# A change to a kernel

A Trainium2 kernel in raw Bass. Each change is traced through the code before it is run; then its result is given, and at the end why.

## The inputs

From the reference program:

~~~python
kernel_name = 'mk_decoder_postln_d2_seqx_r8_98fb0b'
~~~

The reference program's inputs, by name, type and shape:

~~~text
x: float32 [8, 128, 512]
ctx_4096: float32 [8, 128, 512]
mask_1x1xSxS2_ff0: float32 [1, 1, 128, 128]
L0_attn_w_down: float32 [128, 512]
L0_attn_b_down: float32 [128]
L0_attn_w_up: float32 [512, 128]
L0_attn_b_up: float32 [512]
L0_attn_gate1: float32 []
L0_attn_hy_in_w: float32 [552, 128]
L0_attn_hy_conv_w: float32 [288, 1, 7]
L0_attn_hy_conv_b: float32 [288]
L0_attn_hy_dt_bias: float32 [4]
L0_attn_hy_A_log: float32 [4]
L0_attn_hy_D: float32 [4]
L0_attn_hy_fcD_w: float32 [4, 256]
L0_attn_hy_norm_w: float32 [256]
L0_attn_hy_out_w: float32 [128, 256]
L0_xattn_Wq: float32 [1536, 512]
L0_xattn_Wk: float32 [384, 512]
L0_xattn_Wv: float32 [384, 512]
L0_xattn_Wo: float32 [512, 1536]
L0_ffn_gate_w: int32 [512, 1792]
L0_ffn_gate_z: int32 [4, 1792]
L0_ffn_gate_s: float32 [4, 1792]
L0_ffn_up_w: int32 [512, 1792]
L0_ffn_up_z: int32 [4, 1792]
L0_ffn_up_s: float32 [4, 1792]
L0_ffn_down_w: int32 [1792, 512]
L0_ffn_down_z: int32 [14, 512]
L0_ffn_down_s: float32 [14, 512]
L1_attn_w_qkv: float32 [1536, 512]
L1_attn_b_qkv: float32 [1536]
L1_attn_w_out: float32 [512, 512]
L1_attn_b_out: float32 [512]
L1_xattn_Wq: float32 [4096, 512]
L1_xattn_Wk: float32 [1024, 512]
L1_xattn_Wv: float32 [1024, 512]
L1_xattn_Wo: float32 [512, 4096]
L1_xattn_q_norm_w: float32 [128]
L1_xattn_k_norm_w: float32 [128]
L1_ffn_W: float32 [512, 512]
L1_ffn_b: float32 [512]
L1_ffn_A: float32 [8, 16, 512]
L1_ffn_B: float32 [8, 512, 16]
L1_ffn_router_W: float32 [8, 512]
L1_ffn_router_b: float32 [8]
~~~

## The kernel

This version passes the check below. Parts that the changes do not touch are left out, as marked.

~~~python
import itertools
import math
from contextlib import ExitStack
import numpy as np
import concourse.bass as bass
from concourse import mybir
from concourse.alu_op_type import AluOpType as ALU
FP32 = mybir.dt.float32
F32R = mybir.dt.float32r
INT32 = mybir.dt.int32
ACT = mybir.ActivationFunctionType
AX = mybir.AxisListType.X
P = 128
B, S, D = 8, 128, 512
KC = D // P
TOK = B * S
HALF = 512
# ... lines 18 to 34 left out
class Late:
    def __init__(self, sb, pb):
# ... lines 37 to 39 left out
        self.o_hi, self.o_lo = (sb("late_" + n, [P, 2, KC, D], F32R) for n in ("o_hi", "o_lo"))
        self.r_w, self.r_b = sb("late_r_w", [P, KC, B]), sb("late_r_b", [B, B])
        self.raw_o = sb("late_raw_o", [P, KC, D])
        self.bias = self.raw_o[:, 1, :]
class Chain:
    def __init__(self, eng, sem, per=0, turn=0):
        self.eng, self.sem, self.base, self.n, self.per = eng, sem, turn * per, 0, per
# ... lines 47 to 95 left out
def norm_scalar(act, m, s):
    for b in range(B):
        act.wait_ge(s["turned"], b + 1)
        act.activation(m.xT_hi[:, :, b * P:(b + 1) * P], m.norm_bank[b % 2][:, :].rearrange("p (c n) -> p c n", c=KC),
                       ACT.Copy).then_inc(s["hi"], 1)
# ... lines 101 to 108 left out
def hydra_stage(nc, m, io, sem):
    with ExitStack() as ctx:
# ... lines 111 to 160 left out
        s = {n: sem("hy_" + n) for n in (
# ... lines 162 to 164 left out
            "u_tr", "u", "mixed", "up_mm", "xres", "resid", "c_hi", "c_lo")}
        def token(t):
            return slice(t * P, (t + 1) * P)
        with nc.Block() as block:
            @block.sync
            def _(sp_):
# ... lines 171 to 183 left out
                sp_.wait_ge(s["c_lo"], KC)
# ... lines 185 to 190 left out
            def _(pool):
# ... lines 192 to 213 left out
                for c in range(KC):
                    pool.wait_ge(s["c_hi"], c + 1)
                    pool.tensor_tensor(m.cT_lo[:, c, :], xT0[:, c, :], raw(m.cT_hi[:, c, :]), ALU.subtract).then_inc(s["c_lo"], 1)
# ... lines 217 to 220 left out
            def _(pe):
# ... lines 222 to 253 left out
                def mixed_sum(i, t):
# ... lines 255 to 258 left out
                    for src in SUMMED:
                        last = pe.matmul(bank[2 + t % 2][:, 0:DIN], m.ident[:, :], prod[n % PRODS][:, src, :], start=src == 0, stop=src == L - 1)
# ... lines 261 to 326 left out
            def _(act):
# ... lines 328 to 330 left out
                def out_xsT(i, t):
                    act.wait_ge(s["xs_tr"], L * i + t + 1)
                    act.activation(xsT[:, :, token(t)], bank[t % 2][:, 0:DIN].rearrange("p (c n) -> p c n", c=2), ACT.Copy).then_inc(s["xs_T"], 1)
# ... lines 334 to 339 left out
                def out_yT(i, t):
# ... lines 341 to 343 left out
                    act.activation(yT[:, t % 2, :, :], bank[4 + t % 2][:, 0:DIN].rearrange("p (c n) -> p c n", c=2), ACT.Copy).then_inc(s["y_T"], 1)
                def out_rows(i, t):
# ... lines 346 to 350 left out
                    act.activation(u_tok[:, t % 2, :], bank[t % 2][:, 0:DM], ACT.Copy, scale=rms[:, t:t + 1]).then_inc(s["o_out"], 1)
                def out_uT(i, t):
                    act.wait_ge(s["u_tr"], L * i + t + 1)
                    act.activation(uT[:, token(t)], bank[t % 2][:, DM:2 * DM], ACT.Copy).then_inc(s["u"], 1)
                for h in range(2):
                    act.wait_ge(s["mid"], h + 1)
                    act.activation(x_mid[:, h * HALF:(h + 1) * HALF], bank[2 + h][:, :], ACT.Gelu, bias=b_down[:, :]).then_inc(s["mid_act"], 1)
# ... lines 358 to 361 left out
                for i in range(LAYERS):
                    for t in range(L):
                        act.wait_ge(s["z_mm"], L * i + t + 1)
                        act.activation(z_act[:, t, :], bank[t % 2][:, 0:DIN], ACT.Silu)
                        act.activation(dt_raw[:, t, :, :].rearrange("p a h -> p (a h)"), bank[t % 2][:, DIN:ZDT], ACT.Copy).then_inc(s["z_out"], 1)
                    act.wait_ge(s["sp_in"], i + 1)
                    act.activation(sp[1][:, :], sp[0][:, :], ACT.Exp).then_inc(s["sp_exp"], 1)
                    for t in range(L):
                        silu_xbc(i, t)
                        if i == 0 and 1 <= t <= KC:
                            act.wait_ge(ld["ctx"], 16)
                            act.activation(m.cT_hi[:, t - 1, :], xT0[:, t - 1, :], ACT.Copy).then_inc(s["c_hi"], 1)
# ... lines 374 to 523 left out
def cross0_stage(nc, m, io, sem):
    G, HD, Q = 4, 96, 4
    ROW, BLOCKS = 32, 3
    FEATS = G * HD
    KEYS = 2 * P
# ... lines 529 to 533 left out
    with ExitStack() as ctx:
# ... lines 535 to 549 left out
        qT = sb("qT", [P, 2, BLOCKS, 2 * P])
        prob = sb("prob", [P, 3, Q, KEYS])
        prT = sb("prT", [P, 2 * Q, P])
        peak, total, inv = (sb(n, [P, 3, Q]) for n in ("peak", "total", "inv"))
        score = pb("score", 4 * HALF)
        score4 = score[:, :].rearrange("p (r n) -> p r n", r=4)
        turn = pb("turn", 2 * HALF)
        pv, rows = pb("pv"), pb("rows")
        m.norm_bank = [pv, rows]
        s = {n: sem("xa0_" + n) for n in (
            "k_hi", "k_lo", "v_hi", "v_lo", "ld_q", "ld_o", "ld_next", "hi", "split_q", "split_o", "pre_mm", "pre_ev", "q_mm", "q",
            "score", "peak", "exp", "inv", "norm", "turn", "prT", "pv", "out_hi", "out_lo", "rows", "add")}
# ... lines 562 to 570 left out
        def blocks(w, c):
# ... lines 572 to 576 left out
        with nc.Block() as block_:
            @block_.sync
            def _(sp):
                src = io["wq0"].rearrange("(c p) (g i n) -> p c g i n", p=P, g=G, i=Q)
                out = io["wo0"].rearrange("(g i j f) n -> f g i j n", g=G, i=Q, j=BLOCKS)
                for i in range(Q):
# ... lines 583 to 586 left out
                    for g in range(G):
                        sp.dma_start(raw_q[:, :, g * HD:(g + 1) * HD], src[:, :, g, i, :]).then_inc(s["ld_q"], 16)
# ... lines 589 to 592 left out
                    for g in range(G):
                        sp.dma_start(raw_o[g * ROW:(g + 1) * ROW, :, :], out[:, g, i, :, :]).then_inc(s["ld_o"], 16)
# ... lines 595 to 600 left out
            def _(pool):
                def split(src, hi, lo, done, n):
                    one = m.ones[:, 0:1].unsqueeze(2).unsqueeze(2).to_broadcast(list(src.shape)) if len(src.shape) == 4 else \
                        bc(m.ones[:, 0:1], 2, [P, 1, src.shape[2]])
                    pool.tensor_tensor(hi, src, one, ALU.mult).then_inc(s["hi"], 1)
                    pool.wait_ge(s["hi"], n)
                    pool.tensor_tensor(lo, src, raw(hi), ALU.subtract).then_inc(done, 1)
                def split_q(i, c):
# ... lines 609 to 615 left out
                    split(mixed(raw_q, c), blocks(hi, c), blocks(lo, c), s["split_q"], (PIECES_Q + PIECES_O) * i + c + 1)
# ... lines 617 to 631 left out
                for t in range(STEPS):
# ... lines 633 to 635 left out
                    if t < UNITS:
                        pool.wait_ge(s["inv"], t + 1)
                        pool.tensor_tensor(prob[:, t % 3, :, :], prob[:, t % 3, :, :], bc(inv[:, t % 3, :], 2, [P, Q, KEYS]),
                                           ALU.mult).then_inc(s["norm"], 1)
# ... lines 640 to 646 left out
            def _(pe):
# ... lines 648 to 677 left out
                def item(n):
                    if n >= 4:
                        pe.wait_ge(s["pre_ev"], n - 3)
                    return score4[:, n % 4, :]
                idle_products(pe, m, turn[:, 0:P], 4)
# ... lines 683 to 697 left out
                def scores(u):
# ... lines 699 to 703 left out
                    if u:
                        pe.wait_ge(s["exp"], u)
                    for j in range(BLOCKS):
                        for r in range(G):
                            part = slice(r * ROW, (r + 1) * ROW)
                            last = pe.matmul(score4[:, r, 0:KEYS], qT[part, p % 2, j, (u % 2) * P:(u % 2 + 1) * P], kT[part, j, b, :],
                                             start=j == 0, stop=j == BLOCKS - 1)
                    last.then_inc(s["score"], 1)
                def turned(u):
                    pe.wait_ge(s["norm"], u + 1)
                    if u:
                        pe.wait_ge(s["prT"], u)
                    for r in range(G):
                        for k in range(2):
                            n = 2 * r + k
                            last = pe.transpose(turn[:, n * P:(n + 1) * P], prob[:, u % 3, r, k * P:(k + 1) * P], m.ident[:, :])
                    last.then_inc(s["turn"], 1)
                def values(u):
                    b = u % B
                    pe.wait_ge(s["prT"], u + 1)
# ... lines 724 to 727 left out
                    for j in range(BLOCKS):
                        for k in range(2):
                            for r in range(G):
                                f = r * HD + j * ROW
                                last = pe.matmul(pv[r * ROW:(r + 1) * ROW, j * P:(j + 1) * P], v[:, b, k, f:f + ROW], prT[:, 2 * r + k, :],
                                                 start=k == 0, stop=k == 1)
                    last.then_inc(s["pv"], 1)
# ... lines 735 to 748 left out
                def turn_batch(b):
                    u = UNITS - B + b
                    pe.wait_ge(s["out_lo"], min(u + 2, UNITS))
                    batch_turn(pe, m, n1, b, pv[:, :])
                for t in range(STEPS):
                    if t == 1:
                        idle_products(pe, m, turn[:, 0:P], 5)
# ... lines 756 to 759 left out
                    if t >= UNITS:
                        pe.wait_ge(s["exp"], UNITS)
                        idle_products(pe, m, score4[:, 0, 0:P], (6, 1, 5, 10)[t - UNITS])
# ... lines 763 to 778 left out
            def _(act):
                def evac(n):
                    if n < 2 * CTX_ITEMS:
                        act.wait_ge(s["pre_mm"], n + 1)
                    else:
                        act.wait_ge(s["q_mm"], n - 2 * CTX_ITEMS + 1)
                    return score4[:, n % 4, :]
                def evac_v(b, k, n):
                    act.activation(v[:, b, k, :], evac(n)[:, 0:FEATS], ACT.Copy).then_inc(s["pre_ev"], 1)
                def evac_k(x, k, n):
                    j, h = x // 2, x % 2
                    act.activation(kT[:, j, 4 * h:4 * h + 4, k * P:(k + 1) * P], evac(n).rearrange("p (b n) -> p b n", n=P),
                                   ACT.Copy).then_inc(s["pre_ev"], 1)
                def evac_q(f, src):
                    for n, j in enumerate(wide_blocks(f)):
                        last = act.activation(qT[:, f // 2 % 2, j, :], src[:, n * 2 * P:(n + 1) * 2 * P], ACT.Copy, scale=1.0 / math.sqrt(HD))
                    return last.then_inc(s["q"], 1)
                def high_first(b):
                    act.wait_ge(n0["turned"], b + 1)
                    act.activation(m.xT_hi[:, :, b * P:(b + 1) * P], m.norm_bank[b % 2][:, :].rearrange("p (c n) -> p c n", c=KC),
                                   ACT.Copy).then_inc(n0["hi"], 1)
                for c in range(KC):
                    act.activation(v_hi[:, c, :], raw_v[:, c, :], ACT.Copy).then_inc(s["v_hi"], 1)
                for c in range(KC):
                    act.activation(blocks(k_hi, c), mixed(raw_k, c), ACT.Copy).then_inc(s["k_hi"], 1)
                for b in range(B):
                    evac_v(b, 0, b)
# ... lines 806 to 810 left out
                for b in range(B):
                    evac_v(b, 1, CTX_ITEMS + b)
                for n in range(2 * BLOCKS):
                    evac_k(n, 1, CTX_ITEMS + B + n)
                for f in range(3):
                    evac_q(f, evac(2 * CTX_ITEMS + f))
                for t in range(STEPS):
                    u = t - 2
                    if 0 <= u < UNITS:
                        act.wait_ge(s["turn"], u + 1)
                        if u:
                            act.wait_ge(s["pv"], u)
                        act.activation(prT[:, :, :].rearrange("p h n -> p (h n)"), turn[:, :], ACT.Copy).then_inc(s["prT"], 1)
                    u = t - 4
                    if UNITS - B <= u < UNITS:
                        batch_high(act, m, n1, u % B, pv[:, :])
                    if t < UNITS:
                        act.wait_ge(s["peak"], t + 1)
                        if t >= 3:
                            act.wait_ge(s["turn"], t - 2)
                        for r in range(G):
                            last = act.activation(prob[:, t % 3, r, :], score4[:, r, 0:KEYS], ACT.Exp, bias=peak[:, t % 3, r:r + 1],
                                                  accum_out=total[:, t % 3, r:r + 1])
                        last.then_inc(s["exp"], 1)
                    u = t - 2
                    if 0 <= u < UNITS:
                        act.wait_ge(s["pv"], u + 1)
                        if u >= 2:
                            act.wait_ge(s["rows"], u - 1)
                        act.activation(out_hi[:, u % 2, :], pv[:, 0:BLOCKS * P], ACT.Copy).then_inc(s["out_hi"], 1)
                    f = t + 3
                    if f < FILLS:
                        act.wait_ge(s["q_mm"], f + 1)
                        evac_q(f, rows[:, :])
            @block_.vector
            def _(dve):
# ... lines 847 to 849 left out
                for c in range(KC):
                    dve.wait_ge(s["k_hi"], c + 1)
                    dve.tensor_tensor(blocks(k_lo, c), mixed(raw_k, c), raw(blocks(k_hi, c)), ALU.subtract).then_inc(s["k_lo"], 1)
                norm_vector(dve, m, n0)
                dve.wait_ge(n0["x"], B)
                for t in range(STEPS):
                    if t < UNITS:
                        dve.wait_ge(s["score"], t + 1)
                        if t >= 3:
                            dve.wait_ge(s["exp"], t - 2)
                        dve.tensor_reduce(peak[:, t % 3, :], score4[:, :, 0:KEYS], AX, ALU.max, negate=True).then_inc(s["peak"], 1)
                    u = t - 4
                    if UNITS - B <= u < UNITS:
                        batch_low(dve, m, n1, u % B, pv[:, :])
# ... lines 864 to 869 left out
                        dve.tensor_tensor(m.xtok[:, b, :], m.xtok[:, b, :], rows[:, :], ALU.add).then_inc(s["add"], 1)
# ... lines 871 to 873 left out
                    if t < UNITS:
                        dve.wait_ge(s["exp"], t + 1)
                        if t >= 3:
                            dve.wait_ge(s["norm"], t - 2)
                        dve.reciprocal(inv[:, t % 3, :], total[:, t % 3, :]).then_inc(s["inv"], 1)
                    u = t - 2
                    if 0 <= u < UNITS:
# ... lines 881 to 883 left out
                        dve.tensor_tensor(out_lo[:, u % 2, :], pv[:, 0:BLOCKS * P], raw(out_hi[:, u % 2, :]), ALU.subtract).then_inc(s["out_lo"], 1)
# ... lines 885 to 887 left out
def cross1_stage(nc, m, io, sem):
    G, HD, Q = 8, 128, 4
# ... lines 890 to 893 left out
    with ExitStack() as ctx:
# ... lines 895 to 899 left out
        q_hi, q_lo, kv_hi, kv_lo, o_hi, o_lo = m.late.q_hi, m.late.q_lo, m.late.kv_hi, m.late.kv_lo, m.late.o_hi, m.late.o_lo
# ... lines 901 to 904 left out
        qT = sb("qT", [P, Q, S])
# ... lines 906 to 908 left out
        peak, total, inv = (sb(n, [P, 2, Q]) for n in ("peak", "total", "inv"))
        out_hi, out_lo = (sb(n, [P, 2, Q, S], F32R) for n in ("out_hi", "out_lo"))
        qp, kvp, qt, score = m.late.bank
        kt, turn, mixed, rows = (pb(n) for n in ("kt", "turn", "mixed", "rows"))
        s = {n: sem("xa1_" + n) for n in (
            "ld_q", "ld_kv", "ld_o", "ld_c", "kv0_hi", "q0_hi", "kv0_lo", "q0_lo", "hi", "split_q", "split_kv", "split_o",
            "nw", "kv_mm", "q_mm", "ksq", "v", "v_lo", "sq", "ssq", "ms", "rs", "qn", "kn", "qk_turn", "kT", "qT", "score", "masked",
            "peak", "exp", "inv", "norm", "turn", "prT", "pr_lo", "pv", "out_hi", "out_lo", "rows", "add")}
        n4 = norm_sems(sem, "n4")
        with nc.Block() as block:
            @block.sync
            def _(sp):
                wq, wk, wv = (io[n].rearrange("(c p) n -> p c n", p=P) for n in ("wq1", "wk1", "wv1"))
                wo = io["wo1"].rearrange("(g h d) n -> g d h n", h=Q, d=HD)
                for g in range(G + 1):
# ... lines 924 to 933 left out
                    if g == G:
# ... lines 935 to 941 left out
                        sp.dma_start(m.late.bias, io["f_b"].partition_broadcast(P)).then_inc(s["ld_c"], 16)
# ... lines 943 to 954 left out
            def _(pool):
                pieces = itertools.count(1)
                def split(src, hi, lo, done):
                    one = bc(m.ones[:, 0:1], 2, [P, src.shape[1], src.shape[2]])
                    pool.tensor_tensor(hi, src, one, ALU.mult).then_inc(s["hi"], 1)
                    pool.wait_ge(s["hi"], next(pieces))
                    pool.tensor_tensor(lo, src, raw(hi), ALU.subtract).then_inc(done, 1)
# ... lines 962 to 974 left out
                def split_o(g, i):
# ... lines 976 to 980 left out
                    split(raw_o[:, c, :], o_hi[:, g % 2, c, :], o_lo[:, g % 2, c, :], s["split_o"])
# ... lines 982 to 986 left out
                for t in range(STEPS):
                    u = t - 2
                    if 0 <= u < UNITS:
                        pool.wait_ge(s["inv"], u + 1)
                        pool.tensor_tensor(prob[:, u % 2, :, :], prob[:, u % 2, :, :], bc(inv[:, u % 2, :], 2, [P, Q, S]),
                                           ALU.mult).then_inc(s["norm"], 1)
# ... lines 993 to 1018 left out
            def _(pe):
# ... lines 1020 to 1046 left out
                def turn_qk(u):
                    pe.wait_ge(s["qn"], u + 1)
                    pe.wait_ge(s["kn"], u + 1)
                    if u:
                        pe.wait_ge(s["qT"], u)
# ... lines 1052 to 1057 left out
                def scores(u):
                    pe.wait_ge(s["qT"], u + 1)
                    if u:
                        pe.wait_ge(s["masked"], u)
                    for h in range(Q):
                        last = pe.matmul(score[:, h * P:(h + 1) * P], qT[:, h, :], kT[:, :], start=True, stop=True)
                    last.then_inc(s["score"], 1)
                def turned(u):
                    pe.wait_ge(s["norm"], u + 1)
                    if u:
                        pe.wait_ge(s["pr_lo"], u)
                    for h in range(Q):
                        last = pe.transpose(turn[:, h * P:(h + 1) * P], prob[:, u % 2, h, :], m.ident[:, :])
                    last.then_inc(s["turn"], 1)
                def values(u):
# ... lines 1073 to 1076 left out
                    three(pe, mixed[:, :], v_hi[:, u % 3, :], v_lo[:, u % 3, :], pr_hi[:, :, :].rearrange("p h n -> p (h n)"),
                          pr_lo[:, :, :].rearrange("p h n -> p (h n)"), True, True).then_inc(s["pv"], 1)
                def out_rows(u):
# ... lines 1080 to 1085 left out
                    for h in range(Q):
                        last = three(pe, rows[:, :], out_hi[:, u % 2, h, :], out_lo[:, u % 2, h, :],
                                     o_hi[:, g % 2, h, :], o_lo[:, g % 2, h, :], h == 0, h == Q - 1)
# ... lines 1089 to 1136 left out
                base(2, "qT", UNITS)
                out_rows(UNITS - 1)
                turn_batch(UNITS - 2)
                base(3, "masked", UNITS)
                turn_batch(UNITS - 1)
            @block.scalar
            def _(act):
                for i in range(2):
                    act.activation(kv_hi[:, 0, 2 * i:2 * i + 2, :], raw_kv[:, 2 * i:2 * i + 2, :], ACT.Copy).then_inc(s["kv0_hi"], 1)
                for i in range(2):
                    act.activation(q_hi[:, 0, 2 * i:2 * i + 2, :], raw_q[:, 2 * i:2 * i + 2, :], ACT.Copy).then_inc(s["q0_hi"], 1)
                act.wait_ge(s["nw"], 1)
                for t in range(STEPS):
                    u = t - 1
                    if 0 <= u < UNITS:
                        act.wait_ge(s["qk_turn"], u + 1)
                        if u:
                            act.wait_ge(s["score"], u)
                        act.activation(kT[:, :], kt[:, 0:P], ACT.Copy, scale=nw2[:, :]).then_inc(s["kT"], 1)
                        act.activation(qT[:, :, :].rearrange("p h n -> p (h n)"), qt[:, :], ACT.Copy).then_inc(s["qT"], 1)
                    if t < UNITS:
# ... lines 1158 to 1162 left out
                        if t >= 3:
                            act.wait_ge(s["pv"], t - 2)
                        act.activation(v_hi[:, t % 3, :], kvp[:, HD:KW], ACT.Copy).then_inc(s["v"], 1)
                    u = t - 2
                    if 0 <= u < UNITS:
                        act.wait_ge(s["turn"], u + 1)
                        if u:
                            act.wait_ge(s["pv"], u)
                        act.activation(pr_hi[:, :, :].rearrange("p h n -> p (h n)"), turn[:, :], ACT.Copy).then_inc(s["prT"], 1)
# ... lines 1172 to 1180 left out
                    if 0 <= u < UNITS:
                        act.wait_ge(s["pv"], u + 1)
                        if u >= 2:
                            act.wait_ge(s["rows"], u - 1)
                        act.activation(out_hi[:, u % 2, :, :].rearrange("p h n -> p (h n)"), mixed[:, :], ACT.Copy).then_inc(s["out_hi"], 1)
                    u = t - 1
                    if 0 <= u < UNITS:
                        act.wait_ge(s["peak"], u + 1)
                        for h in range(Q):
                            last = act.activation(prob[:, u % 2, h, :], prob[:, u % 2, h, :], ACT.Exp, bias=peak[:, u % 2, h:h + 1],
                                                  accum_out=total[:, u % 2, h:h + 1])
                        last.then_inc(s["exp"], 1)
            @block.vector
            def _(dve):
# ... lines 1195 to 1204 left out
                for t in range(STEPS):
                    u = t - 2
                    if 0 <= u < UNITS:
                        dve.wait_ge(s["exp"], u + 1)
                        if u >= 2:
                            dve.wait_ge(s["norm"], u - 1)
                        dve.reciprocal(inv[:, u % 2, :], total[:, u % 2, :]).then_inc(s["inv"], 1)
# ... lines 1212 to 1217 left out
                        dve.tensor_tensor(m.xtok[:, b, :], m.xtok[:, b, :], rows[:, :], ALU.add).then_inc(s["add"], 1)
# ... lines 1219 to 1222 left out
                    if t < UNITS:
                        dve.wait_ge(s["v"], t + 1)
                        if t >= 3:
                            dve.wait_ge(s["pv"], t - 2)
                        dve.tensor_tensor(v_lo[:, t % 3, :], kvp[:, HD:KW], raw(v_hi[:, t % 3, :]), ALU.subtract).then_inc(s["v_lo"], 1)
                    u = t - 2
                    if 0 <= u < UNITS:
                        dve.wait_ge(s["prT"], u + 1)
                        if u:
                            dve.wait_ge(s["pv"], u)
                        dve.tensor_tensor(pr_lo[:, :, :].rearrange("p h n -> p (h n)"), turn[:, :],
# ... lines 1234 to 1245 left out
                    if 0 <= u < UNITS:
                        dve.wait_ge(s["score"], u + 1)
                        if u >= 2:
                            dve.wait_ge(s["turn"], u - 1)
                        dve.tensor_tensor(prob[:, u % 2, :, :], score[:, :].rearrange("p (h n) -> p h n", h=Q),
                                          bc(mask[:, :], 1, [P, Q, S]), ALU.add).then_inc(s["masked"], 1)
                        dve.wait_ge(s["masked"], u + 1)
                        if u >= 2:
                            dve.wait_ge(s["exp"], u - 1)
                        dve.tensor_reduce(peak[:, u % 2, :], prob[:, u % 2, :, :], AX, ALU.max, negate=True).then_inc(s["peak"], 1)
# ... lines 1256 to 1293 left out
def ffn0_stage(nc, m, io, sem):
# ... lines 1295 to 1299 left out
    with ExitStack() as ctx:
# ... lines 1301 to 1315 left out
        rows = [pb(f"rows{i}") for i in range(2)]
# ... lines 1317 to 1343 left out
        with nc.Block() as block:
            @block.sync
            def _(sp):
# ... lines 1347 to 1365 left out
                sp.dma_start(m.scales[0:3 * AC, :], io["b_qkv"].rearrange("(r n) -> r n", n=P)).then_inc(s["ld_next"], 16)
# ... lines 1367 to 1408 left out
            def _(pe):
# ... lines 1410 to 1437 left out
                def turn(b):
# ... lines 1439 to 1463 left out
                for b in range(4):
                    turn(b)
                    out_rows(LATE + b)
                for b in range(4, B):
                    idle_products(pe, m, ring[RING - 1][:, 0:P], (0, 5, 7, 1)[b - 4])
                    turn(b)
            @block.scalar
            def _(act):
                def part(n, i):
                    act.wait_ge(s["grp"], 8 * n + i + 1)
                    act.activation(acc[:, n % SETS, i // 2, :], ring[(8 * n + i) % RING][:, :], ACT.Copy, scale=column(n, i)).then_inc(s["ca"], 1)
                def high(n):
# ... lines 1476 to 1479 left out
                    act.activation(h_hi[:, hb % 2, k, :], acc[:, n % SETS, 2, :], ACT.Copy).then_inc(s["h_hi"], 1)
                def down_high(T):
# ... lines 1482 to 1484 left out
                    for k in range(MT):
                        act.wait_ge(s["dn_w"], MT * T + k + 1)
                        act.activation(dn_hi[:, p % 2, slot_of(T) + k, :], dn_w[:, k, :], ACT.Copy).then_inc(s["dn_hi"], 1)
                act.wait_ge(s["sT_mm"], 1)
                act.activation(sT[:, :, :, :].rearrange("p a c t -> p (a c t)"), ring[RING - 1][:, 0:2 * KC * TILES], ACT.Copy).then_inc(s["sT"], 1)
# ... lines 1490 to 1534 left out
                    dve.tensor_tensor(m.xtok[:, b, :], m.xtok[:, b, :], rows[r % 2][:, :], ALU.add).then_inc(s["add"], 1)
# ... lines 1536 to 1570 left out
AH = 32
AD = D // AH
HC = P // AD
AC = AH // HC
# ... lines 1575 to 1592 left out
def batch_high(act, m, s, b, bank):
    act.wait_ge(s["turned"], b + 1)
    act.activation(m.xT_hi[:, :, b * P:(b + 1) * P], bank.rearrange("p (c n) -> p c n", c=KC), ACT.Copy).then_inc(s["hi"], 1)
# ... lines 1596 to 1599 left out
def self_stage(nc, m, io, sem):
    UNITS = B * AC
    PAIR = 2 * P
    ROW = 32
    PADDED = AH * ROW
    STEPS = 4 * (B - 1) + 12
    SMALL = 1
    QK_AT = {0: (0, 1), 2: (0, 2), 4: (0, 3), 5: (1, 0), 6: (1, 1), 9: (1, 2), 12: (1, 3), 13: (2, 0), 14: (2, 1), 17: (2, 2),
             20: (2, 3), 21: (3, 0), 22: (3, 1), 23: (3, 2), 24: (3, 3)}
    V_AT = {1: 0, 3: 1, 7: 2, 8: 3, 15: 4, 16: 5, 25: 6, 28: 7}
    ROWS_AT = {10: 0, 11: 1, 18: 2, 19: 3, 26: 4, 27: 5, 31: 6, 35: 7}
    LAST_PAIR = B // 2 - 1
    def unit(u):
        p, k = u // (2 * AC), u % (2 * AC)
        i, c = (k // AC, k % AC) if p == LAST_PAIR else (k % 2, k // 2)
# ... lines 1615 to 1617 left out
    def earlier(table, t):
        return sum(1 for x in table if x < t)
    with ExitStack() as ctx:
# ... lines 1621 to 1627 left out
        raw_q, raw_k = (m.pre[:, n * KC * D:(n + 1) * KC * D].rearrange("p (c n) -> p c n", c=KC) for n in range(2))
        raw_v = work[:, :].rearrange("p (c n) -> p c n", c=KC)
        prob = m.pre[:, 0:3 * HC * S].rearrange("p (a h n) -> p a h n", a=3, h=HC)
        prT = work[:, :].rearrange("p (a h n) -> p a h n", a=2, h=HC)
        KEYS = AC * 2 * PAIR
        kv = sb("kv", [P, 2, KEYS + 2 * PADDED])
        k_own = kv[:, :, 0:KEYS].rearrange("p a (c n s) -> p a c n s", c=AC, n=2)
        v_pad = kv[:, :, KEYS:KEYS + 2 * PADDED].rearrange("p a (i x) -> p a i x", i=2)
        raw_o = kv[:, 1, 0:KC * D].rearrange("p (c n) -> p c n", c=KC)
        raw_c = kv[:, 0, :].rearrange("p (c n) -> p c n", c=KC)
        qT = sb("qT", [P, 2, AC, PAIR])
        alibi = sb("alibi", [P, AC, HC, S])
        oT_hi, oT_lo = (sb(n, [P, 2, AC, P], F32R) for n in ("oT_hi", "oT_lo"))
        own, par = m.own, sb("par", [P, 2])
        bias = sb("bias", [P, 3, AC])
        kb = sb("kb", [P, AC, 2])
        bias_o = sb("bias_o", [P, D])
        peak, total, inv = (sb(n, [P, 3, HC]) for n in ("peak", "total", "inv"))
        score = pb("score", 4 * HALF)
        score4 = score[:, :].rearrange("p (j n) -> p j n", j=4)
        turn = pb("turn", HC * S)
        pv = pb("pv")
# ... lines 1650 to 1656 stand in the diff
            for n, out in ((0, q_out), (1, k_out)):
                if out is None:
                    continue
                for k in range(KC):
                    if first is not None:
                        pe.wait_ge(first, k + 1)
                    f = slice(n * D + c * P, n * D + (c + 1) * P)
                    last = three(pe, out, w_hi[:, k, f], w_lo[:, k, f], m.xT_hi[:, k, cols], m.xT_lo[:, k, cols], k == 0, k == KC - 1)
            return last
        def batch_v(pe, b, out):
            for k in range(KC):
                last = three(pe, out, m.xT_hi[:, k, b * P:(b + 1) * P], m.xT_lo[:, k, b * P:(b + 1) * P],
                             wv_hi[:, k, :], wv_lo[:, k, :], k == 0, k == KC - 1)
            return last
        def evac_k(act, p, c, src):
# ... lines 1672 to 1684 stand in the diff
                cols = io["w_qkvT"].rearrange("(c p) n -> p c n", p=P)
                sp.dma_start(raw_v, cols[:, :, 2 * D:3 * D]).then_inc(s["ld_v"], 16)
                for c in range(AC):
                    sp.dma_start(alibi[:, c, :, :], io["alibi"].rearrange("(c h) q k -> c q h k", h=HC)[c, :, :, :]).then_inc(s[f"ld_alibi{c}"], 16)
                    if c == 1:
                        sp.dma_start(raw_o, io["w_oT"].rearrange("(c p) n -> p c n", p=P)).then_inc(s["ld_o"], 16)
                        sp.dma_start(bias_o[:, :], io["b_out"].partition_broadcast(P)).then_inc(s["ld_small"], 16)
                sp.wait_ge(s["k_lo"], KC)
                for n, w in enumerate(("wk1", "wv1")):
                    sp.dma_start(first_kv(m)[:, :, n * P:(n + 1) * P], io[w].rearrange("(c p) n -> p c n", p=P)[:, :, 0:P]).then_inc(s["ld_next"], 16)
                ctxT = io["ctxT"].rearrange("(c p) n -> p c n", p=P)
                sp.wait_ge(s["score"], UNITS - 2 * AC)
                sp.dma_start(raw_c[:, 0:2, :], ctxT[:, 0:2, :]).then_inc(s["ld_c"], 16)
                sp.wait_ge(s["pv"], UNITS - 2 * AC)
                sp.dma_start(raw_c[:, 2:4, :], ctxT[:, 2:4, :]).then_inc(s["ld_c"], 16)
                sp.wait_ge(s["turn"], UNITS)
                sp.dma_start(first_q(m), io["wq1"].rearrange("(c p) n -> p c n", p=P)[:, :, 0:D]).then_inc(s["ld_next"], 16)
                sp.wait_ge(s["ld_next"], 48)
            @block.gpsimd
            def _(pool):
                zeros = kv[:, :, KEYS:KEYS + 2 * PADDED].rearrange("p a (y x) -> p a y x", x=2 * ROW)
                for a in range(2):
                    pool.memset(zeros[:, a, :, AD:2 * ROW - AD], 0.0).then_inc(s["zeros"], 1)
                pool.wait_ge(s["ld_small"], 16 * SMALL)
                for t in range(STEPS):
                    if t - 2 in ROWS_AT:
                        batch_rstd(pool, m, n3, ROWS_AT[t - 2])
                    u = t - 1
                    if 0 <= u < UNITS:
                        pool.wait_ge(s["inv"], u + 1)
                        pool.tensor_tensor(prob[:, u % 3, :, :], prob[:, u % 3, :, :], bc(inv[:, u % 3, :], 2, [P, HC, S]), ALU.mult).then_inc(s["norm"], 1)
                    if t < B:
                        pool.tensor_tensor(m.xtok[:, t, :], m.xtok[:, t, :], bias_o[:, :], ALU.add).then_inc(s["res"], 1)
                    if UNITS - 4 <= t < UNITS:
                        k = t - (UNITS - 4)
                        pool.wait_ge(s["c_hi"], k + 1)
                        pool.tensor_tensor(m.cT_lo[:, k, :], raw_c[:, k, :], raw(m.cT_hi[:, k, :]), ALU.subtract).then_inc(s["c_lo"], 1)
            @block.tensor
            def _(pe):
# ... lines 1724 to 1729 stand in the diff
                    for j in range(4):
                        rows = slice(ROW * j, ROW * (j + 1))
                        last = pe.matmul(score4[:, j, 0:PAIR].rearrange("p (n k) -> p n k", n=2),
                                         qT[rows, p % 2, c, i * P:(i + 1) * P],
                                         k_own[rows, p % 2, c, :, i * P:(i + 1) * P], start=True, stop=True)
                    last.then_inc(s["score"], 1)
                def turned(u):
                    pe.wait_ge(s["norm"], u + 1)
                    if u:
                        pe.wait_ge(s["prT"], u)
                    for h in range(HC):
                        last = pe.transpose(turn[:, h * P:(h + 1) * P], prob[:, u % 3, h, :], m.ident[:, :])
                    last.then_inc(s["turn"], 1)
                def values(u):
                    b, c = unit(u)
                    pe.wait_ge(s["prT"], u + 1)
                    pe.wait_ge(s["vt"], b + 1)
                    if u:
                        pe.wait_ge(s["oT_lo"], u)
                    if earlier(ROWS_AT, u):
                        pe.wait_ge(n3["lo"], earlier(ROWS_AT, u))
                    for n in range(2):
                        for j in range(4):
                            h = c * HC + 2 * j + n
                            last = pe.matmul(pv[ROW * j:ROW * (j + 1), 0:P],
                                             v_pad[:, b // 2 % 2, b % 2, h * ROW:(h + 1) * ROW],
                                             prT[:, u % 2, 2 * j + n, :], start=n == 0, stop=n == 1)
                    last.then_inc(s["pv"], 1)
                def out_rows(b):
                    pe.wait_ge(s["oT_lo"], units_until(b))
                    pe.wait_ge(s["o_lo"], 1)
                    for c in range(AC):
                        last = three(pe, proj[:, :], oT_hi[:, b % 2, c, :], oT_lo[:, b % 2, c, :], wo_hi[:, c, :], wo_lo[:, c, :],
                                     c == 0, c == AC - 1)
                    last.then_inc(s["rows"], 1)
                pe.transpose(proj[:, 0:3 * AC], m.scales[0:3 * AC, :], m.ident[0:3 * AC, 0:3 * AC]).then_inc(s["bias_mm"], 1)
                idle_products(pe, m, pv[:, 0:P], 5)
                def proj_free(t):
                    before = max((x for x in (*QK_AT, *V_AT, *ROWS_AT) if x < t), default=-1)
                    if before in QK_AT:
                        pe.wait_ge(s["qk"], earlier(QK_AT, t) + 1)
                    elif before in V_AT:
                        pe.wait_ge(s["vt"], earlier(V_AT, t))
                    elif before in ROWS_AT:
                        pe.wait_ge(s["add"], earlier(ROWS_AT, t))
                    else:
                        pe.wait_ge(s["bias"], 1)
                pair_qk(pe, 0, 0, score4[:, 0, 0:PAIR], None, s["q_lo"]).then_inc(s["proj"], 1)
                pair_qk(pe, 0, 0, None, score4[:, 1, 0:PAIR], s["k_lo"]).then_inc(s["proj"], 1)
                pe.wait_ge(s["zeros"], 2)
                for t in range(STEPS):
                    if t < UNITS:
                        scores(t)
                    if t in (29, 30, 32, 33, 34):
                        pe.wait_ge(s["prT"], min(t - 2, UNITS))
                        idle_products(pe, m, turn[:, 0:P], 5)
# ... lines 1786 to 1789 left out
                    if t in QK_AT:
                        proj_free(t)
                        pair_qk(pe, *QK_AT[t], proj[:, 0:PAIR], proj[:, PAIR:HALF]).then_inc(s["proj"], 1)
                    if t in V_AT:
                        proj_free(t)
                        if t == 1:
                            pe.wait_ge(s["v_lo"], 1)
                        batch_v(pe, V_AT[t], proj[:, :]).then_inc(s["proj"], 1)
                    if t in ROWS_AT:
                        proj_free(t)
                        out_rows(ROWS_AT[t])
                    if t == STEPS - 2:
                        pe.wait_ge(s["prT"], UNITS)
                        idle_products(pe, m, turn[:, 0:P], 10)
                    if t - 3 in ROWS_AT:
                        pe.wait_ge(s["oT_lo"], min(t - 2, UNITS))
                        batch_turn(pe, m, n3, ROWS_AT[t - 3], pv[:, :])
            @block.scalar
            def _(act):
                act.wait_ge(s["bias_mm"], 1)
                act.activation(bias[:, :, :].rearrange("p n c -> p (n c)"), proj[:, 0:3 * AC], ACT.Copy).then_inc(s["bias"], 1)
                for k in range(KC):
                    act.activation(w_hi[:, k, 0:D], raw_q[:, k, :], ACT.Copy).then_inc(s["q_hi"], 1)
# ... lines 1813 to 1838 stand in the diff
                    if t:
                        evac(t - 1)
                    u = t - 2
                    if 0 <= u < UNITS:
                        act.wait_ge(s["turn"], u + 1)
                        if u >= 2:
                            act.wait_ge(s["pv"], u - 1)
                        act.activation(prT[:, u % 2, :, :].rearrange("p h n -> p (h n)"), turn[:, :], ACT.Copy).then_inc(s["prT"], 1)
                    u = t - 3
                    if 0 <= u < UNITS:
                        b, c = unit(u)
                        act.wait_ge(s["pv"], u + 1)
                        if b >= 2:
                            act.wait_ge(s["rows"], b - 1)
                        act.activation(oT_hi[:, b % 2, c, :], pv[:, 0:P], ACT.Identity,
                                       bias=bias[:, 2, c:c + 1]).then_inc(s["oT_hi"], 1)
                    if t < UNITS:
                        act.wait_ge(s["peak"], t + 1)
                        for h in range(HC):
                            last = act.activation(prob[:, t % 3, h, :], prob[:, t % 3, h, :], ACT.Exp, bias=peak[:, t % 3, h:h + 1],
                                                  accum_out=total[:, t % 3, h:h + 1])
                        last.then_inc(s["exp"], 1)
            @block.vector
            def _(dve):
                for k in range(KC):
                    dve.wait_ge(s["q_hi"], k + 1)
                    dve.tensor_tensor(w_lo[:, k, 0:D], raw_q[:, k, :], raw(w_hi[:, k, 0:D]), ALU.subtract).then_inc(s["q_lo"], 1)
                dve.wait_ge(s["bias"], 1)
                dve.tensor_reduce(par[:, :], own[:, :].rearrange("p (a n) -> p n a", n=2), AX, ALU.add).then_inc(s["par"], 1)
                dve.wait_ge(s["par"], 1)
                dve.tensor_tensor(kb[:, :, :], bc(bias[:, 1, :], 2, [P, AC, 2]), bc(par[:, :], 1, [P, AC, 2]), ALU.mult).then_inc(s["kb"], 1)
# ... lines 1870 to 1884 stand in the diff
                        dve.tensor_tensor(m.xtok[:, b, :], m.xtok[:, b, :], proj[:, :], ALU.add).then_inc(s["add"], 1)
                    if t < UNITS:
                        dve.wait_ge(s["score"], t + 1)
                        if t >= 3:
                            dve.wait_ge(s["turn"], t - 2)
                        c = unit(t)[1]
                        if t < 2 * AC and t % 2 == 0:
                            dve.wait_ge(s[f"ld_alibi{c}"], 16)
                        dve.scalar_tensor_tensor(prob[:, t % 3, :, :].rearrange("p (j n) k -> p j (n k)", n=2), score4[:, :, 0:PAIR],
                                                 1.0 / math.sqrt(AD), alibi[:, c, :, :].rearrange("p (j n) k -> p j (n k)", n=2),
                                                 ALU.mult, ALU.add).then_inc(s["masked"], 1)
                        dve.wait_ge(s["masked"], t + 1)
                        dve.tensor_reduce(peak[:, t % 3, :], prob[:, t % 3, :, :], AX, ALU.max, negate=True).then_inc(s["peak"], 1)
                    u = t - 1
                    if 0 <= u < UNITS:
                        dve.wait_ge(s["exp"], u + 1)
                        dve.reciprocal(inv[:, u % 3, :], total[:, u % 3, :]).then_inc(s["inv"], 1)
                    u = t - 3
                    if 0 <= u < UNITS:
                        b_, c = unit(u)
                        dve.wait_ge(s["oT_hi"], u + 1)
                        dve.scalar_tensor_tensor(oT_lo[:, b_ % 2, c, :], pv[:, 0:P], bias[:, 2, c:c + 1],
                                                 raw(oT_hi[:, b_ % 2, c, :]), ALU.add, ALU.subtract).then_inc(s["oT_lo"], 1)
# ... lines 1908 to 1912 left out
                    if t == 1:
                        dve.wait_ge(s["ld_o"], 16)
                        dve.tensor_copy(wo_hi[:, :, :], raw_o).then_inc(s["o_hi"], 1)
                    if t == 2:
                        dve.wait_ge(s["o_hi"], 1)
                        dve.tensor_tensor(wo_lo[:, :, :], raw_o, raw(wo_hi[:, :, :]), ALU.subtract).then_inc(s["o_lo"], 1)
                    if UNITS - 4 <= t < UNITS:
                        k = t - (UNITS - 4)
                        dve.wait_ge(s["ld_c"], 32)
                        dve.tensor_copy(m.cT_hi[:, k, :], raw_c[:, k, :]).then_inc(s["c_hi"], 1)
                dve.wait_ge(s["c_lo"], KC)
# ... lines 1924 to 1926 left out
def lora_stage(nc, m, io, sem):
    with ExitStack() as ctx:
# ... lines 1929 to 1935 left out
        b_hi, b_lo = m.late.o_hi[:, 0, 0, :], m.late.o_lo[:, 0, 0, :]
        q_hi, q_lo, q = (sb(n, [P, KC, B]) for n in ("q_hi", "q_lo", "q"))
        lg, pr, wide = sb("lg", [B, E_]), sb("pr", [B, E_]), sb("wide", [B, E_, R_])
        pk, tot, inv = (sb(n, [B, 1]) for n in ("pk", "tot", "inv"))
# ... lines 1940 to 1943 left out
        rows = [*m.late.bank, pb("rows4")]
# ... lines 1945 to 1947 left out
        s = {n: sem("lo_" + n) for n in (
            "chain", "q", "logits", "lg", "exp", "wide", "wide_T", "route", "low", "t", "t_hi", "t_lo", "res", "rows", "add", "shift", "stored")}
        n5 = norm_sems(sem, "n5")
        with nc.Block() as block:
# ... lines 1952 to 1958 left out
            def _(pool):
                for b in range(B):
                    pool.tensor_tensor(m.xtok[:, b, :], m.xtok[:, b, :], m.late.bias, ALU.add).then_inc(s["res"], 1)
# ... lines 1962 to 1995 left out
            def _(act):
                act.wait_ge(s["lg"], 1)
                act.activation(pr[:, :], lg[:, :], ACT.Exp, bias=pk[:, :], accum_out=tot[:, :]).then_inc(s["exp"], 1)
                for n in range(2):
                    bs = slice(4 * n, 4 * n + 4)
                    act.wait_ge(s["t"], n + 1)
                    act.activation(t_hi[:, bs, :], t[:, bs, :], ACT.Copy).then_inc(s["t_hi"], 1)
                for b in range(B):
                    act.wait_ge(s["shift"], b + 1)
                    act.activation(m.xtok[:, b, :], m.xtok[:, b, :], ACT.Identity, bias=shift[:, b:b + 1],
                                   scale=m.rstd[:, b:b + 1]).then_inc(n5["x"], 1)
            @block.vector
            def _(dve):
                ch = Chain(dve, s["chain"])
                for src, dst in ((m.xT_hi, q_hi), (m.xT_lo, q_lo)):
                    ch.step(dve.tensor_reduce(dst[:, :, :].rearrange("p c b -> p (c b)"),
                                              raw(src[:, :, :]).rearrange("p c (b s) -> p (c b) s", s=S)[:, :, Q_FIRST:Q_END], AX, ALU.add))
# ... lines 2013 to 2017 left out
                dve.wait_ge(s["exp"], 1)
                ch.step(dve.reciprocal(inv[:, :], tot[:, :]))
                ch.step(dve.tensor_scalar(pr[:, :], pr[:, :], inv[:, :], SCALING, ALU.mult, ALU.mult))
# ... lines 2021 to 2035 left out
                for b in range(B):
                    dve.wait_ge(s["rows"], b + 1)
                    dve.wait_ge(s["res"], b + 1)
                    dve.tensor_tensor(m.xtok[:, b, :], m.xtok[:, b, :], rows[b % len(rows)][:, :], ALU.add).then_inc(s["add"], 1)
# ... lines 2040 to 2046 left out
def program(nc, io):
    with ExitStack() as ctx:
# ... lines 2049 to 2053 left out
        for n, stage in enumerate(STAGES):
            used = []
            if n == SHARED:
                m.late = Late(sb, lambda name: ctx.enter_context(nc.psum_tensor(name, [P, HALF], FP32)))
# ... lines 2058 to 2064 left out
def own_features():
    return np.repeat(np.eye(HC, dtype=np.float32), AD, axis=0)
def alibi_bias():
    slopes = np.float32(1.0) / np.power(np.float32(2.0), np.arange(1, AH + 1, dtype=np.float32) * np.float32(8 / AH))
    bias = slopes[:, None] * np.arange(1 - S, 1, dtype=np.float32)[None, :]
    causal = np.arange(S)[:, None] >= np.arange(S)[None, :]
    return np.where(causal[None], bias[:, None, :], np.float32(-1e9)).astype(np.float32)
# ... lines 2072 to 2104 left out
~~~

## The check

Each version is built for the chip and then run in the instruction-level simulator with its race detector on. The run must end, and the outputs must be finite and agree with the reference within bounds. A version can fail by a data race, a semaphore race, a deadlock, NaN or inf, wrong values, a read of memory that it has not written, or a refusal by the build. The simulator fills memory that was never written with NaN and refuses most reads of bytes that still belong to an earlier tile.

## Change 1, to the kernel above

~~~diff
--- before.py
+++ after.py
@@ -1650,7 +1650,7 @@
         proj = pb("proj")
         s = {n: sem("sa_" + n) for n in (
             "ld_v", "ld_o", "ld_small", "ld_alibi0", "ld_alibi1", "ld_alibi2", "ld_alibi3", "ld_c", "ld_next", "bias_mm", "bias", "q_hi", "q_lo", "k_hi", "k_lo", "v_hi", "v_lo",
-            "o_hi", "o_lo", "par", "kb", "zeros", "res", "proj", "qk", "vt", "score", "masked", "peak", "exp", "inv", "norm", "turn", "prT", "pv", "oT_hi", "oT_lo", "rows", "add", "c_hi", "c_lo")}
+            "o_hi", "o_lo", "par", "kb", "zeros", "res", "proj", "q", "qk", "vt", "score", "masked", "peak", "exp", "inv", "norm", "turn", "prT", "pv", "oT_hi", "oT_lo", "rows", "add", "c_hi", "c_lo")}
         n3 = norm_sems(sem, "n3")
         def pair_qk(pe, p, c, q_out, k_out, first=None):
             cols = slice(p * PAIR, (p + 1) * PAIR)
@@ -1672,13 +1672,13 @@
             for n in range(2):
                 last = act.activation(k_own[:, p % 2, c, n, :], src, ACT.Identity, bias=kb[:, c, n:n + 1], scale=par[:, n:n + 1])
             last.then_inc(s["qk"], 1)
-        def evac_q(act, p, c, src):
-            return act.activation(qT[:, p % 2, c, :], src, ACT.Identity, bias=bias[:, 0, c:c + 1])
-        def evac_v(act, b, src):
+        def evac_q(dve, p, c, src):
+            dve.tensor_scalar(qT[:, p % 2, c, :], src, bias[:, 0, c:c + 1], None, ALU.add).then_inc(s["q"], 1)
+        def evac_v(dve, b, src):
             heads = src.rearrange("p (a n d) -> p a n d", n=2, d=AD)
             blocks = v_pad[:, b // 2 % 2, b % 2, :].rearrange("p (a x) -> p a x", x=2 * ROW)
-            act.activation(blocks[:, :, 0:AD], heads[:, :, 0, :], ACT.Copy)
-            act.activation(blocks[:, :, 2 * ROW - AD:2 * ROW], heads[:, :, 1, :], ACT.Copy).then_inc(s["vt"], 1)
+            dve.tensor_copy(blocks[:, :, 0:AD], heads[:, :, 0, :])
+            dve.tensor_copy(blocks[:, :, 2 * ROW - AD:2 * ROW], heads[:, :, 1, :]).then_inc(s["vt"], 1)
         with nc.Block() as block:
             @block.sync
             def _(sp):
@@ -1724,6 +1724,7 @@
                 def scores(u):
                     b, c = unit(u)
                     p, i = b // 2, b % 2
+                    pe.wait_ge(s["q"], AC * p + c + 1)
                     pe.wait_ge(s["qk"], AC * p + c + 1)
                     if u:
                         pe.wait_ge(s["masked"], u)
@@ -1813,26 +1814,17 @@
                 for k in range(KC):
                     act.activation(w_hi[:, k, D:2 * D], raw_k[:, k, :], ACT.Copy).then_inc(s["k_hi"], 1)
                 act.wait_ge(s["kb"], 1)
-                act.wait_ge(s["proj"], 1)
-                evac_q(act, 0, 0, score4[:, 0, 0:PAIR])
                 act.wait_ge(s["proj"], 2)
                 evac_k(act, 0, 0, score4[:, 1, 0:PAIR])
                 def evac(t):
-                    if t in QK_AT or t in V_AT:
-                        act.wait_ge(s["proj"], 2 + earlier(QK_AT, t) + earlier(V_AT, t) + 1)
                     if t in QK_AT:
                         p, c = QK_AT[t]
+                        act.wait_ge(s["q"], earlier(QK_AT, t) + 2)
                         if p == 1:
                             act.wait_ge(s["o_lo"], 1)
                         if p >= 2:
                             act.wait_ge(s["score"], 2 * AC * (p - 1))
-                        evac_q(act, p, c, proj[:, 0:PAIR])
                         evac_k(act, p, c, proj[:, PAIR:HALF])
-                    if t in V_AT:
-                        b = V_AT[t]
-                        if b >= 4:
-                            act.wait_ge(s["pv"], 2 * AC * (b // 2 - 1))
-                        evac_v(act, b, proj[:, :])
                 for t in range(STEPS):
                     if t - 4 in ROWS_AT:
                         batch_high(act, m, n3, ROWS_AT[t - 4], pv[:, :])
@@ -1870,15 +1862,32 @@
                 for k in range(KC):
                     dve.wait_ge(s["k_hi"], k + 1)
                     dve.tensor_tensor(w_lo[:, k, D:2 * D], raw_k[:, k, :], raw(w_hi[:, k, D:2 * D]), ALU.subtract).then_inc(s["k_lo"], 1)
+                dve.wait_ge(s["proj"], 1)
+                evac_q(dve, 0, 0, score4[:, 0, 0:PAIR])
                 dve.wait_ge(s["ld_v"], 16)
                 dve.tensor_copy(wv_hi[:, :, :], raw_v).then_inc(s["v_hi"], 1)
                 dve.wait_ge(s["v_hi"], 1)
                 dve.tensor_tensor(wv_lo[:, :, :], raw_v, raw(wv_hi[:, :, :]), ALU.subtract).then_inc(s["v_lo"], 1)
+                def evac(t):
+                    if t in QK_AT or t in V_AT:
+                        dve.wait_ge(s["proj"], 2 + earlier(QK_AT, t) + earlier(V_AT, t) + 1)
+                    if t in QK_AT:
+                        p, c = QK_AT[t]
+                        if p >= 2:
+                            dve.wait_ge(s["score"], 2 * AC * (p - 1))
+                        evac_q(dve, p, c, proj[:, 0:PAIR])
+                    if t in V_AT:
+                        b = V_AT[t]
+                        if b >= 4:
+                            dve.wait_ge(s["pv"], 2 * AC * (b // 2 - 1))
+                        evac_v(dve, b, proj[:, :])
                 for t in range(STEPS):
                     joins = t - 1 in ROWS_AT
                     b = ROWS_AT.get(t - 1)
                     if t - 4 in ROWS_AT:
                         batch_low(dve, m, n3, ROWS_AT[t - 4], pv[:, :])
+                    if t:
+                        evac(t - 1)
                     if joins:
                         dve.wait_ge(s["res"], b + 1)
                         dve.wait_ge(s["rows"], b + 1)
~~~

### Trace

1. The diff in order.
- Semaphore list: `"q"` is added, under prefix `sa_`.
- `evac_q` moves from ScalarE to VectorE: a `tensor_scalar` writes `qT`, reads PSUM and `bias`, and increments `q`.
- `evac_v` moves to VectorE: two `tensor_copy` into `v_pad`, the second incrementing `vt`.
- `scores` gains a wait on `q`.
- The ScalarE prologue loses the `proj` 1 wait and `evac_q`. Its `evac` loses the `proj` waits, the V branch and the `pv` wait, and gains a `q` wait.
- The VectorE prologue gains `evac_q` on `score4[:, 0]`. Its loop gains `evac(t - 1)` between `batch_low` and the join.

2. Sizes: AH=32, AD=16, HC=8, AC=4, UNITS=32, STEPS=40, PAIR=256, ROW=32, KEYS=2048, PADDED=1024. `proj` is one bank. `score4[:, 0]` and `score4[:, 1]` are 512 floats apart, so they are different banks.

3. Operands. `dve.tensor_scalar(qT[...], src, bias[:, 0, c:c + 1], None, ALU.add)` has one PSUM tensor input, a `[P,1]` fp32 scalar and an fp32 SBUF output of 256 columns. The scalar's bytes come from ScalarE's `bias` activation, and `dve.wait_ge(s["bias"], 1)` stands earlier in the VectorE stream. The arithmetic is the old Identity plus bias. For V, `heads` is [P,16,2,16], and `blocks` is [P,16,64] sliced at 0:16 and 48:64, so both copies are [P,16,16]. The Trainium skill's PSUM page lets VectorE read PSUM at element alignment and allows one PSUM tensor input. Legal.

4. Does the `q` count match? The prologue gives q=1. Event t=0, `(0,1)`, gives q=2, and ScalarE waits for `earlier(QK_AT, 0) + 2` = 2. Event t=13, `(2,0)`, has seven earlier events (0, 2, 4, 5, 6, 9, 12), so the wait is 9, and VectorE's count after that event is 1+8=9. Event 24 has 14 earlier, so the wait is 16, the final count. `scores` waits for `AC * p + c + 1`: 1 for unit 0, and 16 for unit 27 with p=3, c=3. QK_AT runs in p, c order, so the count names the right block. `q` has only VectorE as incrementer, and `vt` likewise.

5. Can ScalarE and VectorE read `proj` in the same cycle, a bank collision? VectorE reads it in `evac_q`, whose completion raises `q`. ScalarE reads the upper half only after `act.wait_ge(s["q"], earlier(QK_AT, t) + 2)`. VectorE's next reads of `proj` belong to a later table entry, and the keys of QK_AT, V_AT and ROWS_AT are disjoint. That entry's product first passes `proj_free`, which waits for `qk`, raised by ScalarE's last read. After a QK event PE waits `earlier(QK_AT, t) + 1`; at t=1 that is 2, which is the prologue plus event 0. The VectorE read is covered through q, then ScalarE, then `qk`. After a V event the `vt` wait names VectorE's own second copy. Serialised.

6. Prologue banks. PE writes `score4[:, 0]` and raises `proj` to 1; VectorE then reads that bank while PE writes `score4[:, 1]`, another bank. ScalarE reads bank 1 after `proj` 2. `scores(0)` overwrites both only after q≥1 and qk≥1. The added `q` wait is what protects bank 0, because ScalarE's `qk` no longer implies that read.

7. ScalarE lost its `proj` waits. For QK events, `q` is raised after VectorE's `proj` wait. At t=13, V events 1, 3, 7 and 8 precede, so VectorE waits 2+7+4+1=14: the two prologue products, eleven earlier ones, and this one. PE increments `proj` only in these products, in program order. Closed.

8. The removed V waits also ordered ScalarE's later writes. `prT` lies in `work`, the same bytes as `raw_v`. Could `prT` of unit 0 land before VectorE has read `raw_v`? ScalarE waits `turn` 1; the transpose waits `norm` 1; Pool waits `inv` 1; VectorE's first reciprocal comes after the `wv_lo` subtraction in its FIFO stream. The chain reaches `raw_v` without the old wait.

9. Overwrites of `qT` and `v_pad`. `qT` slot 0 is rewritten at p=2 behind `score` 8, when units 0 to 7 have been read; slot 1 at p=3 behind 16. `v_pad` for b=4 and b=5 waits `pv` 8, and b=6 and b=7 wait 16, as the diff carries these over. Pool zeroes columns 16:48 of each 64 and VectorE writes the others, so nothing overlaps. `raw_o` occupies the first 2048 floats of `kv` slot 1, which is `k_own` slot 1; ScalarE keeps `o_lo` for p=1. `v_pad` begins at float 2048, clear of it. The `ctxT` load over slot 0 waits `score` 24 and `pv` 24, and PE reached those through `q`, `qk` and `vt`.

10. The first of the two V copies has no increment. Its reader waits on `vt` from the second copy. The Trainium skill describes VectorE's queue as strict FIFO, and an instruction after another starts when the eight-stage pipe empties. No later VectorE instruction reads `v_pad` directly, so the stale same-engine read it warns of has no reader here. The reader is PE, behind the later copy's semaphore.

11. Deadlock. VectorE now stops at trip t for PE's product of trip t-1.
- Trip 1: `evac(0)` waits `proj` 3. PE trip 0 issues `scores(0)` with q=1 and qk=1, then `pair_qk(0,1)` after `bias`. VectorE needs nothing of its own trip 1 for that.
- Trip 2: `evac(1)` waits `proj` 4, the V product, which needs `v_lo` (before the loop) and qk≥2. ScalarE gives that in its trip 1 after VectorE's q=2. PE's `scores(1)` needs `masked` 1 from VectorE trip 0.
- Trip 14: `evac(13)` follows `batch_low` for row event 10. That needs ScalarE's `batch_high`, which precedes ScalarE's own `evac(13)`, so there is no crossing.
- Trip 25: `evac(24)` raises q to 16; unit 27 needs it two trips later. Trip 29 is the last with an evacuation, V event 28 for b=7, whose values come later.
The order of `turned` and `values` inside a PE trip is left out (lines 1786 to 1789). VectorE has done trip t-2's reciprocal and `oT_lo` before waiting on PE's trip t-1.

12. Do PE's needs in trip t-1 go beyond VectorE's finished trips? `scores(t-1)` needs `masked` t-1, meaning units through t-2. Row products at 10 need `oT_lo` of unit 6, finished in VectorE trip 9. `proj_free` needs `qk`, `vt` or `add` from an event before t-1, evacuated by trip t-1 at the latest. ScalarE's `q` wait in trip t is met by VectorE before VectorE needs anything of ScalarE's later trip t instructions. No cycle.

13. Weighing. The riskiest access is the split read of the `proj` bank by two engines; `act.wait_ge(s["q"], earlier(QK_AT, t) + 2)` orders it, and `qk` carries both reads to PE. Next is the lost order on `work`, held by the `inv`, `norm`, `turn` chain. Remaining risk lies in unprinted lines. No fault was found, so the forecast is a pass.

Verdict before the run: it passes the check (chance of passing: 90 in 100).

### Result

The version passed the check. It also gave the right result on a Trainium2 chip.

## Why change 1 passed

A near version failed with a data race:

~~~text
RaceCondition: Single-core race (core 0)
READ(sa_qT) without proper synchronization with prior op WRITE(sa_qT) which is DVE instruction #675, but this READ is only synchronized with DVE instructions through #674.
Prior Instruction I-10864 : DVE TensorScalarPtr wait:S[sa_proj]>=1 out=[dt.float32@sa_qT_set:[[2048, 128], [1, 256]]] in=[dt.float32@sa_score_set:[[2048, 128], [1, 256]], dt.float32@sa_bias_set:[[12, 128], [1, 1]]] op0=AluOpType.add reverse0=False op1=AluOpType.bypass reverse1=False apply_transpose=False is_tensor_scalar_addr=False is_scalar_tensor_tensor=False is_tensor_tensor_scan=False negate_second_output=False  update:S[sa_q]++1
[cut]
~~~

From that version to this one:

~~~diff
--- before.py
+++ after.py
@@ -1725,4 +1725,5 @@
                     b, c = unit(u)
                     p, i = b // 2, b % 2
+                    pe.wait_ge(s["q"], AC * p + c + 1)
                     pe.wait_ge(s["qk"], AC * p + c + 1)
                     if u:
~~~

The place most easily broken is block (0, 0) of `qT`. Before the change ScalarE ran `evac_q` and then `evac_k`, so the `qk` increment of the later instruction on the same engine stood for both writes.

Now `dve.tensor_scalar(...)` writes `qT` and raises only `q`. In the loop ScalarE waits for `q` before `evac_k`, so `qk` still implies the `qT` write. The prologue has no such link: ScalarE waits for `kb` and `proj` 2, and neither follows `evac_q(dve, 0, 0, score4[:, 0, 0:PAIR])`. So `qk` can reach 1 while that write is unordered with `scores(0)`.

The near version lacked only `pe.wait_ge(s["q"], AC * p + c + 1)`. Its message names a `TensorScalarPtr` waiting for `sa_proj` >= 1, reading `sa_score_set`, updating `sa_q`: this is the prologue write. The message does not print the reader; it is likely the matmul of `scores(0)` that reads `qT`, ordered with VectorE only through #674, while the write is #675.

With the line, unit 0 waits for `q` 1 and unit 27 for 16. The same wait keeps `scores(0)` from overwriting `score4[:, 0]` while VectorE reads it.

The deciding rule comes from the code and the message: a read on another engine needs a semaphore path from the write's own increment or from one that provably follows it. The chip run was of this version; no chip run of the near version is shown.

The trace in hindsight. The forecast was right. Steps 4 and 6 decided it: step 4 matched the counts 1, 9 and 16, and step 6 saw that `qk` no longer covers the prologue. It named the bank 0 read; the message shows the `qT` write of the same instruction, which step 4's count covers.

Step 10 is false in "an instruction after another starts when the eight-stage pipe empties": the Vector engine page adds that a next op which is not held starts earlier, and the second copy has the first's start quadrants. The claim that PE is safe behind the second copy's increment thus rested on less than stated; the simulator and the chip run both passed. The other counts recompute.

Step 11 notes that lines 1786 to 1789 are left out; the pass settles the deadlock doubt for the simulator.

To carry over. When one of two writes covered by a single semaphore moves to another engine, check for every trip, the prologue included, that the reader waits on the moved write's own increment or on one that provably follows it.
